# A change to a kernel

A Trainium2 kernel in raw Bass. Each change is traced through the code before it is run; then its result is given, and at the end why.

## The inputs

From the reference program:

~~~python
kernel_name = 'mk_gnn_ffn_d2_gnn_r16_ad7b88'
~~~

The reference program's inputs, by name, type and shape:

~~~text
x: float32 [6250, 256]
src: int32 [100000]
dst: int32 [100000]
edge_weight: float32 [100000]
L0_gnn_W: float32 [256, 256]
L0_gnn_bias: float32 [256]
L0_gnn_gamma: float32 [256]
L0_gnn_beta: float32 [256]
L0_ffn_attention_mask: float32 [8, 1, 1, 256]
L0_ffn_wr: float32 [256, 1]
L0_ffn_br: float32 [1]
L0_ffn_w1: float32 [256, 1024]
L0_ffn_b1: float32 [1024]
L0_ffn_w2: float32 [1024, 256]
L0_ffn_b2: float32 [256]
L1_gnn_W1: float32 [256, 256]
L1_gnn_b1: float32 [256]
L1_gnn_W2: float32 [256, 256]
L1_gnn_b2: float32 [256]
L1_gnn_eps: float32 [1]
L1_gnn_offset: float32 [256]
L1_gnn_scale: float32 [256]
L1_ffn_Wr: float32 [256, 8]
L1_ffn_br: float32 [8]
L1_ffn_ln_g: float32 [8, 256]
L1_ffn_ln_b: float32 [8, 256]
L1_ffn_W1: float32 [8, 256, 1024]
L1_ffn_b1: float32 [8, 1024]
L1_ffn_W2: float32 [8, 1024, 256]
L1_ffn_b2: float32 [8, 256]
~~~

## The kernel

This version passes the check below. Parts that the changes do not touch are left out, as marked.

~~~python
from contextlib import ExitStack, contextmanager
import concourse.bass as bass
from concourse import mybir
ALU = mybir.AluOpType
ACT = mybir.ActivationFunctionType
AX = mybir.AxisListType
F32 = mybir.dt.float32
I32 = mybir.dt.int32
U32 = mybir.dt.uint32
F32R = mybir.dt.float32r
BF16 = mybir.dt.bfloat16
P = 128
# ... lines 13 to 18 left out
EP = 125
EJ = E // EP
GC = 20
NG = EJ // GC
EG = 5
BLK = 6 * GC
NBLK = -(-EJ // BLK)
RUN = 8
TP, TB = 50, 25
RUNS_D = -(-(GC * EP + NT * (RUN - 1)) // (RUN * P))
SLOT_C = RUNS_D * RUN
BIG = 8192
CHUNKS = -(-(E + NT * (RUN - 1)) // P)
SLOTS = CHUNKS + NT - 1
TRASH = P * CHUNKS
RECORDS = TRASH + RUNS_D * P * RUN
# ... lines 35 to 43 left out
NE = 8
# ... lines 45 to 52 left out
assert EP * EJ == E and NG * GC == EJ and RUNS_D * RUN * P < BIG and CHUNKS % GSEM == 0 and SLOTS % GB == 0 and RING % GSEM == 0 and NT % GROUP == 0 and GROUPS % 2 == 1
LN_EPS = 1e-5
assert E + NT * (RUN - 1) <= NT * GB * P and CHUNKS <= NT * GB and NT - 1 < RING
assert STEPS - 1 >= NT and GB * (STEPS - 1) >= (GB + 1) * (NT - 1)
assert RUN == 8 and P == 128 and RUNS_D <= 4 and NG <= P and NG % EG == 0 and NT <= TP == 2 * TB and NBLK <= 7 and BLK <= P
# ... lines 58 to 75 left out
def build(nc, x, src, dst, edge_weight, g0_w, g0_bias, g0_gamma, g0_beta, f0_wr_in, f0_br, f0_w1, f0_b1_in, f0_w2, f0_b2_in,
          g1_w1, g1_b1, g1_w2, g1_b2, g1_eps, g1_offset, g1_scale, m_wr, m_br, m_g, m_b, m_w1, m_b1, m_w2, m_b2, out):
    dram = lambda name, shape, dt=F32: nc.dram_tensor(name, shape, dt, kind="Internal").ap()
# ... lines 79 to 89 left out
    with ctx:
        def sem(name):
            return ctx.enter_context(nc.semaphore(name))
        def sb(name, shape, dt=F32, at=None):
            return (at or ctx).enter_context(nc.sbuf_tensor(name, shape, dt))
        s = Steps(nc.vector, sem("vector_step"))
        dma_open = sem("indirect_dma_open")
        psum = ctx.enter_context(nc.psum_tensor("psum", [P, 8, BANK], F32))
        X = sb("X", [P, NT + 1, D])
        ident = sb("ident", [P, P])
        columns = sb("columns", [P, P])
        before = sb("before", [P, P])
# ... lines 102 to 146 left out
            steps(dve.tensor_tensor(spread, of[:, :, 1], of[:, :, 4], ALU.subtract))
            steps(dve.scalar_tensor_tensor(spread, spread, 0.25, spread, ALU.mult, ALU.mult))
            steps(dve.tensor_tensor(var, of[:, :, 2], of[:, :, 5], ALU.add))
            steps(dve.scalar_tensor_tensor(var, var, 1.0 / D, spread, ALU.mult, ALU.add))
        def row_moments(dve, steps):
            moments_of(dve, steps, slice(0, NT))
        var_ready, root_ready = sem("var_ready"), sem("root_ready")
        def row_rstd(dve, steps, eps, n):
            dve.tensor_scalar(rstd[:], moments[:, :, 1], eps, None, ALU.add).then_inc(var_ready, 1)
            dve.wait_ge(root_ready, n)
            steps(dve.reciprocal(rstd[:], rstd[:]))
        def row_root(act, n):
            act.wait_ge(var_ready, n)
            act.activation(rstd[:], rstd[:], ACT.Sqrt).then_inc(root_ready, 1)
        def normalise_tile(dve, to, rows, t):
            return dve.tensor_scalar(to, row(rows, t), moments[:, bass.ds(t, 1), 0], rstd[:, bass.ds(t, 1)],
                                     ALU.subtract, ALU.mult)
# ... lines 164 to 169 stand in the diff
            chunk_hot = at_early("chunk_hot", [P, 2, SLOTS], F32, 4 * SLOTS)
            rows = at_early("rows", [P, 7, 2 * P], F32, 6 * SLOTS)
            field_ints = at_early("field_ints", [P, 2, 4 * P], I32, 6 * SLOTS + 14 * P)
            src_i = here("src_i", [P, EJ], I32)
            dst_i = here("dst_i", [P, EJ], I32)
            fields = here("fields", [P, 2, EJ])
            code, w_e = fields[:, 0, :], fields[:, 1, :]
            tile_b = here("tile_b", [P, EJ], BF16)
            tile_i = code.bitcast(I32)
            hot = here("hot", [P, TP, EJ], BF16)
            in_group = here("in_group", [P, EJ])
            group_of = here("group_of", [P, NBLK, NG])
            earlier = here("earlier", [P, BLK])
            ranker, ranker_f = here("ranker", [P, P], BF16), here("ranker_f", [P, P])
            ones_b = here("ones_b", [P, 1], BF16)
            off_edges = here("off_edges", [P, 1])
            col_total = here("col_total", [P, NBLK, TP])
# ... lines 187 to 198 left out
            slot_columns = here("slot_columns", [P, 6, SLOT_COLUMNS])
            slot_rank, slot_tile_f, ring_no, slot_lo, slot_hi, slot_row = (slot_columns[:, f, :] for f in range(6))
            chunk_of_slot = here("chunk_of_slot", [P, SLOT_COLUMNS])
            slot_rows = here("slot_rows", [3 * SLOT_COLUMNS, P], I32)
            shift = here("shift", [P, NT + 1])
            edges = here("edges", [P, 2 * (NT + 1)])
            spread = here("spread", [P, EG, 2 * (NT + 1)])
            slot_no = here("slot_no", [P, SLOT_COLUMNS])
            run_no = here("run_no", [P, RUNS_D])
            over = here("over", [P, EJ])
            passed = over[:, 0:SLOT_COLUMNS * NT].rearrange("p (k t) -> p k t", t=NT)
            passed_of = over[:, SLOT_COLUMNS * NT:2 * SLOT_COLUMNS * NT].rearrange("p (k t) -> p k t", t=NT)
            ring_start = here("ring_start", [P, CHUNKS // RING])
            moved = here("moved", [P, EG, RUNS_D])
            place = here("place", [P, NG, RUNS_D], I32)
            slot_i, row_i, high_i, column_i = (here(w, [P, 2, GC], I32) for w in ("slot_i", "row_i", "high_i", "column_i"))
            to_row = here("to_row", [P, 2, GC, P])
# ... lines 216 to 222 stand in the diff
            minus_mean = here("minus_mean", [P, NT])
            small_i = value[:].rearrange("p u j f c -> p (u j f c)").bitcast(I32)[:, 0:2 * P + NBLK * NG]
            zero = to_row[:].rearrange("p u j q -> p (u j q)")
            words = 2 * RECORDS // P
            by_row = records.rearrange("(r f) -> r f", f=2)
            src_in, rest_in = sem("src_in"), sem("dst_and_weight_in")
            x_loaded = sem("x_loaded")
            pads_set = sem("pads_set")
            iota_done = sem("iota_done")
            zero_set = sem("zero_set")
            records_clear = sem("records_clear")
            consts_done, hot_done = sem("consts_done"), sem("hot_done")
            counts_made, counts_kept = sem("counts_made"), sem("counts_kept")
            COLUMN_TOTALS, SAME_GROUP, GROUP_TOTALS, SUMS_OVER_GROUPS, RANKED_TILES, FIRSTS, BASES = 1, 2, 3, 5, 7, 8, 9
            COLUMNS_KEPT, GROUPS_KEPT, RUNS_KNOWN = 1, 2, 3
            hi_kept, lo_kept, bases_moved = sem("base_hi_kept"), sem("base_lo_kept"), sem("bases_moved")
            map_ready, map_turned, map_kept = sem("map_ready"), sem("map_turned"), sem("map_kept")
            map_moved, map_in, bounds_spread = sem("map_moved"), sem("map_in"), sem("slot_bounds_spread")
            tiles_ordered = sem("tiles_ordered")
            RANKS_KNOWN, FIRSTS_KNOWN = 1, 2
            spread_ready, edges_spread, placed = sem("spread_ready"), sem("edges_spread"), sem("placed")
            ranked, slots_read = sem("ranked"), sem("slots_read")
            to_row_ready = sem("to_row_ready")
            permuted, across_kept, turned, rec_kept = (sem(w) for w in ("permuted", "across_kept", "records_turned", "rec_kept"))
# ... lines 247 to 253 stand in the diff
                return psum[0:TP, 4 + b // 4, b % 4 * BLK:b % 4 * BLK + columns_of(b)]
            def chunk_groups(k):
# ... lines 256 to 263 stand in the diff
                return range(first, min(NT, first + XN_PER)) if g >= XN_FROM else range(0)
            @block.sync
            def _(sp):
                sp.dma_start(src_i[0:EP, :], src.rearrange("(p j) -> p j", j=EJ)).then_inc(src_in, 16)
                sp.dma_start(dst_i[0:EP, :], dst.rearrange("(p j) -> p j", j=EJ)).then_inc(rest_in, 16)
                sp.dma_start(w_e[0:EP], edge_weight.rearrange("(p j) -> p j", j=EJ)).then_inc(rest_in, 16)
                sp.wait_ge(pads_set, 1)
                sp.dma_start(X[:, 0:NT - 1, :], by_node(x)).then_inc(x_loaded, 16)
                sp.dma_start(X[0:NLAST, NT - 1, :], x[(NT - 1) * P:N, :]).then_inc(x_loaded, 16)
                sp.wait_ge(zero_set, 1)
                sp.dma_start(records.rearrange("(q c) -> q c", q=P), zero[:, 0:words]).then_inc(records_clear, 16)
                sp.wait_ge(hi_kept, 2)
                sp.dma_start(hot[EP:EP + 1, :, :], base_hi[0:TP, :]).then_inc(bases_moved, 16)
                sp.wait_ge(lo_kept, 2)
                sp.dma_start(hot[EP + 1:EP + 2, :, :], base_lo[0:TP, :]).then_inc(bases_moved, 16)
                for t in range(NT):
                    sp.wait_ge(xn_ready, t + 1)
                    sp.dma_start(table[0][t * P:(t + 1) * P, :], xn[:, t % 4, :]).then_inc(stored[t % 4], 16)
                sp.wait_ge(map_kept, 1)
# ... lines 283 to 289 left out
                for u in range(2):
                    sp.wait_ge(scattered[u], 16 * RUNS_D * (NG // 2))
                for u in range(4):
                    sp.wait_ge(stored[u], 16 * (NT // 4 + (u < NT % 4)))
                sp.wait_ge(map_in, 64)
            @block.gpsimd
            def _(pool):
                pool.memset(zero, 0.0).then_inc(zero_set, 1)
                pool.iota(small_i[:, 0:P], [[1, P]], base=0, channel_multiplier=0).then_inc(iota_done, 1)
                pool.iota(small_i[:, P:P + 1], [[0, 1]], base=0, channel_multiplier=1).then_inc(iota_done, 1)
                pool.iota(small_i[:, P + 8:P + 8 + SLOT_COLUMNS], [[P, SLOT_COLUMNS]], base=0, channel_multiplier=1).then_inc(iota_done, 1)
                pool.iota(small_i[:, P + 16:P + 16 + RUNS_D], [[P, RUNS_D]], base=0, channel_multiplier=1).then_inc(iota_done, 1)
                pool.iota(small_i[:, 2 * P:2 * P + NBLK * NG], [[-BLK, NBLK], [GC, NG]], base=0, channel_multiplier=-1).then_inc(iota_done, 1)
                pool.iota(tile_i, [[-1, EJ]], base=0, channel_multiplier=GC).then_inc(iota_done, 1)
                pool.wait_ge(records_clear, 16)
                def scatter(g):
                    if g % EG == 0:
                        pool.wait_ge(placed, g // EG + 1)
                    pool.wait_ge(rec_kept, g + 1)
                    if g >= 1:
                        pool.wait_ge(scattered[(g - 1) % 2], 16 * RUNS_D * ((g - 1) // 2 + 1))
                    pool.sem_inc(dma_open, 1)
# ... lines 312 to 318 stand in the diff
            def _(dve):
                dve.memset(X[:, NT - 1:NT + 1, :], 0.0).then_inc(pads_set, 1)
                dve.wait_ge(iota_done, 6)
                s(dve.tensor_copy(columns[:], small_i[:, 0:P]))
                s(dve.tensor_copy(part[:], small_i[:, P:P + 1]))
                s(dve.memset(ones_b[:], 1.0))
                s(dve.memset(hot[0:EP, NT:TP, :], 0.0))
                s(dve.tensor_copy(slot_no[:], small_i[:, P + 8:P + 8 + SLOT_COLUMNS]))
                s(dve.tensor_copy(run_no[:], small_i[:, P + 16:P + 16 + RUNS_D]))
                s(dve.tensor_scalar(ident[:], columns[:], part[:, 0:1], None, ALU.is_equal))
                s(dve.tensor_scalar(before[:], columns[:], part[:, 0:1], None, ALU.is_gt))
                s(dve.memset(ones[:], 1.0))
                s(dve.tensor_scalar(last_nodes[:], part[:], float(NLAST), None, ALU.is_lt))
                group_v = group_of[:].rearrange("p b g -> p (b g)")
                s(dve.tensor_copy(group_v, small_i[:, 2 * P:2 * P + NBLK * NG]))
                s(dve.tensor_scalar(over[:, 0:NBLK * NG], group_v, float(1 - GC), None, ALU.is_ge))
                s(dve.scalar_tensor_tensor(group_v, group_v, 0.0, over[:, 0:NBLK * NG],
                                           ALU.is_le, ALU.mult))
                s(dve.tensor_copy(in_group[0:NG, :], tile_i[0:NG, :]))
                s(dve.tensor_scalar(over[0:NG, :], in_group[0:NG, :], float(1 - GC), None, ALU.is_ge))
# ... lines 339 to 341 left out
                s(dve.scalar_tensor_tensor(ranker_f[:], ident[:], float(BIG), before[:], ALU.mult, ALU.add))
                s(dve.tensor_scalar(off_edges[:], part[:], float(EP), None, ALU.is_ge))
# ... lines 344 to 351 left out
                s(dve.tensor_scalar(tile_i[0:EP, :], src_i[0:EP, :], 7, None, ALU.logical_shift_right))
                s(dve.tensor_copy(tile_b[0:EP, :], tile_i[0:EP, :]))
                for t in range(NT):
                    dve.tensor_scalar(hot[0:EP, t, :], tile_b[0:EP, :], float(t), None, ALU.is_equal).then_inc(hot_done, 1)
# ... lines 356 to 362 left out
                s(dve.tensor_scalar(src_i[0:EP, :], src_i[0:EP, :], P - 1, None, ALU.bitwise_and))
                s(dve.scalar_tensor_tensor(code[0:EP, :], dst_i[0:EP, :], float(P), src_i[0:EP, :], ALU.mult, ALU.add))
# ... lines 365 to 373 left out
                s(dve.tensor_scalar(padded_i[0:NG, :], total[0:NG, 0:NT], float(RUN - 1), None, ALU.add))
# ... lines 375 to 378 left out
                dve.tensor_scalar(run_slot[0:NG, 0:NT], first_run[0:NG, :], float(RUN), None, ALU.mult).then_inc(counts_kept, 1)
                dve.wait_ge(counts_kept, RUNS_KNOWN)
                dve.wait_ge(counts_made, SUMS_OVER_GROUPS)
                s(dve.tensor_scalar(tile_size_wide[0:NT, :], psum[0:NT, 3, 64:64 + P], float(RUN - 1), None, ALU.add))
                s(dve.scalar_tensor_tensor(size_order[0:NT, :], psum[0:NT, 3, 0:NT], 64.0, columns[0:NT, 0:NT], ALU.mult, ALU.add))
                s(dve.scalar_tensor_tensor(own_order[0:NT, :], psum[0:NT, 3, 64:65], 64.0, part[0:NT, :], ALU.mult, ALU.add))
                s(dve.tensor_scalar(smaller[0:NT, :], size_order[0:NT, :], own_order[0:NT, 0:1], 0.0, ALU.is_lt, ALU.add,
                                    accum_out=rank[0:NT, :]))
                dve.tensor_scalar(rank_hot[0:NT, :], columns[0:NT, 0:NT], rank[0:NT, 0:1], None, ALU.is_equal).then_inc(tiles_ordered, 1)
                dve.wait_ge(tiles_ordered, RANKS_KNOWN)
                dve.wait_ge(counts_made, RANKED_TILES)
                s(dve.tensor_copy(size_of_rank[:, 0:NT], psum[:, 3, 192:192 + NT]))
                s(dve.tensor_copy(rank_tile_f[:, 0:NT], psum[:, 3, 256:256 + NT]))
                s(dve.tensor_tensor_scan(end_of_rank[:, 0:NT], ones[:, 0:NT], size_of_rank[:, 0:NT], 0.0, ALU.mult, ALU.add))
                s(dve.tensor_tensor(first_of_rank[:, 0:NT], end_of_rank[:, 0:NT], size_of_rank[:, 0:NT], ALU.subtract))
                s(dve.scalar_tensor_tensor(smaller[0:NT, :], rank_hot[0:NT, :], 1.0, first_of_rank[0:NT, 0:NT], ALU.mult, ALU.mult,
                                           accum_out=tile_first[0:NT, :]))
                dve.tensor_scalar(first_wide[0:NT, :], ident[0:NT, 0:NT], tile_first[0:NT, 0:1], None, ALU.mult).then_inc(tiles_ordered, 1)
                dve.wait_ge(hi_kept, 2)
                dve.wait_ge(counts_made, BASES)
# ... lines 399 to 404 stand in the diff
                s(dve.tensor_tensor(edges[0:NG, NT + 2:2 * NT + 2], shift[0:NG, 1:NT + 1], shift[0:NG, 0:NT], ALU.subtract))
                def spread_edges(k):
                    n = chunk_groups(k)
                    dve.tensor_tensor(spread[0:NG, 0:n, :], edges[0:NG, :].unsqueeze(1).to_broadcast([NG, n, 2 * (NT + 1)]),
                                      ident[0:NG, EG * k:EG * k + n].unsqueeze(2).to_broadcast([NG, n, 2 * (NT + 1)]),
                                      ALU.mult).then_inc(spread_ready, 1)
                def place_runs(k):
                    n = chunk_groups(k)
                    dve.wait_ge(edges_spread, k + 1)
                    of = psum[:, 7, 0:n * 2 * (NT + 1)].rearrange("p (g e) -> p g e", g=n)
                    four = [P, n, RUNS_D, NT + 1]
                    reached = over[:, 0:n * RUNS_D * (NT + 1)].rearrange("p (g d t) -> p g d t", g=n, d=RUNS_D)
                    s(dve.tensor_tensor(reached, of[:, :, 0:NT + 1].unsqueeze(2).to_broadcast(four),
                                        run_no[:].unsqueeze(1).unsqueeze(3).to_broadcast(four), ALU.is_le))
                    s(dve.tensor_tensor(reached, reached, of[:, :, NT + 1:2 * (NT + 1)].unsqueeze(2).to_broadcast(four), ALU.mult))
                    s(dve.tensor_reduce(moved[:, 0:n, :], reached, AX.X, ALU.add))
                    dve.scalar_tensor_tensor(place[:, EG * k:EG * k + n, :], run_no[:].unsqueeze(1).to_broadcast([P, n, RUNS_D]), float(RUN),
# ... lines 422 to 425 left out
                def order_slots():
                    s(dve.tensor_copy(end_i[:], end_of_rank[:, 0:NT]))
                    s(dve.tensor_scalar(end_i[:], end_i[:], 7, None, ALU.logical_shift_right))
                    s(dve.tensor_tensor(last_slot[:], end_i[:], columns[:, 0:NT], ALU.add))
# ... lines 430 to 435 left out
                    s(dve.tensor_tensor(passed, slot_no[:].unsqueeze(2).to_broadcast(wide), last_slot[:].unsqueeze(1).to_broadcast(wide), ALU.is_gt))
                    s(dve.tensor_reduce(slot_rank, passed, AX.X, ALU.add))
                    for f in range(3):
                        s(dve.tensor_tensor(passed_of, passed, rise[:, f, :].unsqueeze(1).to_broadcast(wide), ALU.mult))
# ... lines 440 to 448 left out
                    s(dve.tensor_scalar(ring_start[:], columns[:, 1:1 + rings], float(RING), None, ALU.mult))
                    s(dve.tensor_tensor(past_ring, chunk_of_slot[:].unsqueeze(2).to_broadcast([P, SLOT_COLUMNS, rings]),
                                        ring_start[:].unsqueeze(1).to_broadcast([P, SLOT_COLUMNS, rings]), ALU.is_ge))
# ... lines 452 to 454 left out
                    for h in range(2):
# ... lines 456 to 458 left out
                        s(dve.tensor_scalar(in_slot[:, of], lo, part[:, 0:1], None, ALU.is_le))
                        s(dve.scalar_tensor_tensor(in_slot[:, of], hi, part[:, 0:1], in_slot[:, of], ALU.is_gt, ALU.mult))
                        s(dve.tensor_scalar(chunk_hot[:, 0, of], first, part[:, 0:1], None, ALU.is_equal))
                        s(dve.tensor_scalar(chunk_hot[:, 1, of], first, float(P), part[:, 0:1], ALU.add, ALU.is_equal))
                def read_slots(g):
                    u = g % 2
                    dve.wait_ge(ranked, g + 1)
                    dve.tensor_reduce(slot_i[0:EP, u, :], psum[0:EP, 2 * u:2 * u + 2, 0:GC * TB].rearrange("p b (j t) -> p j b t", t=TB),
                                      AX.XY, ALU.max).then_inc(slots_read, 1)
                for g in range(NG):
                    u = g % 2
                    if u == 0:
                        read_slots(g)
                        read_slots(g + 1)
                        dve.wait_ge(slots_read, g + 2)
                        dve.tensor_scalar(row_i[0:EP], slot_i[0:EP], 3, P - 1, ALU.logical_shift_right, ALU.bitwise_and)
                        s(dve.tensor_scalar(high_i[0:EP], slot_i[0:EP], 7, 3 * RUN, ALU.logical_shift_right, ALU.bitwise_and))
# ... lines 476 to 482 stand in the diff
                                      to_column[0:EP, u, :, :].unsqueeze(1).to_broadcast([EP, 2, GC, SLOT_C]),
                                      fields[0:EP, :, g * GC:(g + 1) * GC].unsqueeze(3).to_broadcast([EP, 2, GC, SLOT_C]), ALU.mult)
                    for q in range(ROW_PIECES):
# ... lines 486 to 492 stand in the diff
                        place_runs(g // EG + 1)
                    if g == NT // STATS_PER - 1:
                        row_moments(dve, s)
                        dve.tensor_scalar(rstd[:], moments[:, :, 1], 1e-5, None, ALU.add).then_inc(var_ready, 1)
                    if g == NT // STATS_PER + 1:
                        dve.wait_ge(root_ready, 1)
                        s(dve.reciprocal(rstd[:], rstd[:]))
                        dve.scalar_tensor_tensor(minus_mean[:], moments[:, :, 0], -1.0, rstd[:], ALU.mult, ALU.mult).then_inc(scale_ready, 1)
                order_slots()
            @block.scalar
            def _(act):
                act.wait_ge(counts_made, BASES)
                act.copy(base_hi[0:TP, 0:4 * BLK], psum[0:TP, 4, 0:4 * BLK]).then_inc(hi_kept, 1)
                act.copy(base_hi[0:TP, 4 * BLK:EJ], psum[0:TP, 5, 0:EJ - 4 * BLK]).then_inc(hi_kept, 1)
                for g in range(NG):
# ... lines 508 to 517 stand in the diff
                        act.wait_ge(scale_ready, 1)
                    for t in tiles_in(g):
                        if t >= 4:
                            act.wait_ge(stored[t % 4], 16 * (t // 4))
                        act.activation(xn[:, t % 4, :], row(X, t), ACT.Identity, bias=minus_mean[:, t:t + 1],
                                       scale=rstd[:, t:t + 1]).then_inc(xn_ready, 1)
                act.wait_ge(map_turned, 1)
                act.copy(slot_rows[:], psum[0:3 * SLOT_COLUMNS, 7, 0:P]).then_inc(map_kept, 1)
            @block.tensor
            def _(pe):
                for t in range(NT):
                    pe.wait_ge(hot_done, t + 1)
                    for b in range(NBLK):
                        ins = pe.matmul(psum[0:columns_of(b), 0, b * 64 + t:b * 64 + t + 1], hot[0:EP, t, b * BLK:b * BLK + columns_of(b)],
                                        ones_b[0:EP, :], start=True, stop=True)
                ins.then_inc(counts_made, 1)
                pe.wait_ge(consts_done, 1)
                pe.matmul(psum[0:BLK, 1, 0:BLK], in_group[0:NG, 0:BLK], in_group[0:NG, 0:BLK], start=True, stop=True).then_inc(counts_made, 1)
# ... lines 536 to 550 left out
                for b in range(NBLK):
                    n = columns_of(b)
                    pe.matmul(base_bank(b), col_total[0:n, b, :], earlier[0:n, 0:n], start=True, stop=False)
                    ins = pe.matmul(base_bank(b), run_slot[0:NG, :], in_group[0:NG, b * BLK:b * BLK + n], start=False, stop=True)
                ins.then_inc(counts_made, 1)
                def edges_of(k):
                    n = chunk_groups(k)
                    pe.wait_ge(spread_ready, k + 1)
                    if k >= 1:
                        pe.wait_ge(placed, k)
                    pe.matmul(psum[:, 7, 0:n * 2 * (NT + 1)], ones[0:NG, :], spread[0:NG, 0:n, :].rearrange("p g e -> p (g e)"),
                              start=True, stop=True).then_inc(edges_spread, 1)
                def rank(g):
                    if g >= 2:
                        pe.wait_ge(slots_read, g - 1)
                    for b in range(2):
                        ins = pe.matmul(psum[:, 2 * (g % 2) + b, 0:GC * TB].rearrange("p (j t) -> p t j", t=TB), ranker[0:EP + 2, :],
                                        hot[0:EP + 2, b * TB:(b + 1) * TB, g * GC:(g + 1) * GC], start=True, stop=True)
# ... lines 569 to 577 stand in the diff
                rank(1)
                for g in range(NG):
                    u = g % 2
                    if u == 0 and g + 2 < NG:
# ... lines 582 to 588 stand in the diff
                        ins = pe.matmul(sums_of(u), value[0:EP, u, j, :, :].rearrange("p f c -> p (f c)"), to_row[0:EP, u, j, :],
                                        start=j == 0, stop=j == GC - 1)
                    ins.then_inc(permuted, 1)
                    if g % EG == 0 and g // EG + 1 < NG // EG:
                        edges_of(g // EG + 1)
                    if g >= 1:
                        turn(g - 1)
                turn(NG - 1)
                pe.wait_ge(map_ready, 1)
                pe.transpose(psum[0:3 * SLOT_COLUMNS, 7, 0:P], slot_columns[:, 0:3, :].rearrange("p f k -> p (f k)"), ident[:]).then_inc(map_turned, 1)
# ... lines 599 to 604 stand in the diff
                                            ident[:, 0:n], start=True, stop=True)
                    ins.then_inc(bounds_spread, 1)
        A = sb("A", [P, 2 * UNITS, D], at=graph)
        complete = sb("complete", [1, STEPS], at=graph)
        finished = sb("finished", [1, STEPS + 1], at=graph)
        finish_tile = sb("finish_tile", [1, STEPS], I32, at=graph)
        def edge_fields(scope, name):
            return (sb(name + "source", [P, CHUNKS], I32, at=scope), sb(name + "local", [P, SLOTS], at=scope), sb(name + "weight", [P, SLOTS], at=scope))
        HB = HM // P
        norm_scope = ctx.enter_context(ExitStack())
        later_fields = -(-nc.sbuf_base // 32) * 32
        later_field = lambda name, columns, dt, before: nc.alloc_sbuf_tensor_at("e1_" + name, [P, columns], dt, offset=later_fields + 4 * before)
        later = (later_field("source", CHUNKS, I32, 0), later_field("local", SLOTS, F32, CHUNKS), later_field("weight", SLOTS, F32, CHUNKS + SLOTS))
        first_here = lambda what, shape, dt=F32: sb("f0_" + what, shape, dt, norm_scope)
        f0_first = first_here("w1", [P, KD * HB * P])
        f0_first_lo = nc.alloc_sbuf_tensor_at("f0_w1_lo", [P, KD * HB * P], F32R, offset=nc.sbuf_base - 4 * KD * HB * P)
        node_stats = sb("node_stats", [P, KD, NT + 1, 6], at=norm_scope)
        assert nc.sbuf_base >= later_fields + 4 * (CHUNKS + 2 * SLOTS)
# ... lines 623 to 628 left out
        class EdgeFields:
            def __init__(self, here):
                self.code_i, self.local_i = field_ints[:, 0, :], field_ints[:, 1, :]
                self.rows_in = [sem("rows_in0"), sem("rows_in1")]
                self.turned, self.slots_turned = sem("fields_turned"), sem("slots_turned")
# ... lines 634 to 649 left out
            def turn(self, pe):
                for b in range(7):
# ... lines 652 to 654 left out
                    ins = pe.transpose(psum[:, b // 4, b % 4 * P:b % 4 * P + n], rows[0:n, b, 0:2 * P:2], ident[0:n, 0:n])
                    if b in (3, 6):
                        ins.then_inc(self.turned, 1)
# ... lines 658 to 666 left out
            def make(self, dve):
                code_i, local_i = self.code_i, self.local_i
                for h, (start, end) in enumerate(self.halves(CHUNKS)):
                    dve.wait_ge(self.turned, h + 1)
# ... lines 671 to 687 left out
        class FinishedTile:
            def __init__(self, here, name):
                self.rows = here("rows", [P, D])
                self.staged, self.turned = sem(name + "staged"), sem(name + "tile_turned")
            def stage(self, act, k, t):
                wait(act, self.turned, k)
                act.copy(self.rows[:], row(A, t)).then_inc(self.staged, 1)
            def turn(self, pe, k, bank_free, times):
                wait(pe, bank_free, times)
                pe.wait_ge(self.staged, k + 1)
                for i in range(KD):
                    ins = pe.transpose(psum[:, 7, i * P:(i + 1) * P], self.rows[:, i * P:(i + 1) * P], ident[:])
                ins.then_inc(self.turned, 1)
        class NodeRows:
            def __init__(self, here):
# ... lines 703 to 706 left out
                self.xt_out, self.across, self.across_out = (sem("g0_" + w) for w in ("xt_out", "across", "across_out"))
# ... lines 708 to 712 left out
            def keep_turned(self, act, k):
                act.wait_ge(self.tile.turned, k + 1)
                act.copy(self.xt[:].rearrange("p k n -> p (k n)"), psum[:, 7, 0:D]).then_inc(self.xt_out, 1)
            def first_product(self, pe, k):
# ... lines 717 to 722 left out
                ins.then_inc(self.across, 1)
            def count(self, dve, k, t):
                dve.wait_ge(self.across, k + 1)
# ... lines 726 to 733 left out
            def keep_across(self, act, k, t):
                act.wait_ge(self.counted, k + 1)
                act.sem_inc(dma_open, 1)
                act.copy(row(A, t), psum[:, 7, D:2 * D]).then_inc(self.across_out, 1)
        class GraphTiles:
# ... lines 739 to 775 left out
            def keep_turned(self, act, k):
                act.wait_ge(self.tile.turned, k + 1)
                act.copy(self.xt[:].rearrange("p k n -> p (k n)"), psum[:, 7, 0:D]).then_inc(self.xt_out, 1)
# ... lines 779 to 854 left out
            def turn_normal(self, pe, k):
                pe.wait_ge(self.normal_ready, k + 1)
                wait(pe, self.normal_out, k)
                for i in range(KD):
                    ins = pe.transpose(psum[:, self.BANK_OF, i * P:(i + 1) * P], self.normal[:, i * P:(i + 1) * P], ident[:])
                ins.then_inc(self.normal_turned, 1)
            def keep_normal_turned(self, act, k):
                act.wait_ge(self.normal_turned, k + 1)
                wait(act, self.scored, k)
                act.copy(self.normal_t[:], psum[:, self.BANK_OF, 0:D]).then_inc(self.normal_out, 1)
# ... lines 865 to 885 left out
        def aggregate(rows, name, through_mlp, source, local, weight):
# ... lines 887 to 889 left out
            with ExitStack() as scope, nc.Block() as block:
                here = lambda what, shape, dt=F32: sb(name + what, shape, dt, scope)
# ... lines 892 to 951 left out
                def _(dve):
                    def make_routes(n, g):
                        for j in range(g * GSEM, (g + 1) * GSEM):
                            ins = dve.tensor_scalar(route[:, (n * GB + j) % (GB + GSEM), :], columns[:], local[:, n * GB + j:n * GB + j + 1],
                                                    weight[:, n * GB + j:n * GB + j + 1], ALU.is_equal, ALU.mult)
# ... lines 957 to 1012 left out
                def _(pe):
# ... lines 1014 to 1018 left out
                    for n in range(STEPS):
                        u = n % 2
                        for g in range(GROUPS_OF):
# ... lines 1022 to 1026 left out
                            _, at = nc.values_load_multi_w_load_instructions(
                                slot_ring[0:1, first:first + GSEM], engines=(mybir.EngineType.PE,), min_val=0, max_val=RING - 1,
                                skip_runtime_bounds_check_because="the ring's places are below its size")
                            for j in range(g * GSEM, (g + 1) * GSEM):
# ... lines 1031 to 1033 left out
                                ins = pe.matmul(sums_of(c), route[:, c % (GB + GSEM), :], row(got, at[j % GSEM]), start=True, stop=True)
# ... lines 1035 to 1114 left out
        assert f0_w1.shape[1] == HM
        token_scope = ctx.enter_context(ExitStack())
        with nc.Block() as block:
            here = lambda what, shape, dt=F32: sb("f0_" + what, shape, dt, token_scope)
# ... lines 1119 to 1147 left out
            normal, turned, kept = sem("ln1_normal"), sem("ln1_turned"), sem("ln1_kept")
# ... lines 1149 to 1170 left out
            class TopK:
                PRODUCTS = 12
                def __init__(self):
                    of = lambda what, shape, dt=F32: here("topk_" + what, shape, dt)
# ... lines 1175 to 1190 left out
                def search(self, dve, s):
# ... lines 1192 to 1203 left out
                    def find(keys, T, at):
                        wide = [P, DIGITS, NT]
                        for d in range(4):
                            unit = float(16 ** (3 - d))
                            s(dve.tensor_scalar(cand[:], columns[:, 1:1 + DIGITS], unit, T[:, 0:1], ALU.mult, ALU.add))
                            s(dve.tensor_tensor(self.reached[:], keys[:].unsqueeze(1).to_broadcast(wide),
                                                cand[:].unsqueeze(2).to_broadcast(wide), ALU.is_ge))
                            dve.tensor_reduce(hits[:], self.reached[:], AX.X, ALU.add).then_inc(counted, 1)
                            dve.wait_ge(counted_all, at + d + 1)
# ... lines 1213 to 1220 left out
                    s(dve.tensor_scalar(equal[:], hi[:], self.T_hi[:, 0:1], None, ALU.is_equal))
# ... lines 1222 to 1224 left out
                    s(dve.tensor_scalar(equal[:], lo[:], self.T_lo[:, 0:1], None, ALU.is_equal))
# ... lines 1226 to 1254 left out
            def _(pe):
                def turn_back(p):
                    pe.wait_ge(active, KD * (1 + -(-p // PER_STEP)))
                    wait(pe, summed, p - 1)
                    for j, t in enumerate(tiles_in(p)):
                        for k in range(KD):
                            ins = pe.transpose(psum[:, BACK[p % 2], j * D + k * P:j * D + (k + 1) * P], A[:, t, k * P:(k + 1) * P], ident[:])
                    ins.then_inc(back, 1)
                def turn(p):
                    pe.wait_ge(normal, tiles_in(p).stop)
                    wait(pe, kept, p)
                    for j in range(len(tiles_in(p))):
                        for k in range(KD):
                            ins = pe.transpose(psum[:, FORTH, j * D + k * P:j * D + (k + 1) * P], normal_of(p)[:, j, k * P:(k + 1) * P], ident[:])
                    ins.then_inc(turned, 1)
# ... lines 1270 to 1327 left out
            def _(act):
# ... lines 1329 to 1336 left out
                def keep_turned(p):
                    act.wait_ge(turned, p + 1)
                    act.copy(pair_of(A, p), psum[:, FORTH, 0:len(tiles_in(p)) * D].rearrange("p (j d) -> p j d", d=D)).then_inc(kept, 1)
                def round_x(m):
                    act.wait_ge(kept, m + 1)
                    wait(act, hid, HB * (m - 1))
                    act.copy(by_tile(xt_hi[:, m % 2, :, :]), unit_of(m)).then_inc(x_hi_ready, 1)
                def hidden(n, m):
                    wait(act, made, 2 * (m - 1))
                    for q in range(4):
# ... lines 1347 to 1354 left out
                        act.copy(ht_hi[:, m % 2, of], ht[:, of]).then_inc(h_hi, 1)
# ... lines 1356 to 1365 left out
                def keep_made(m):
                    act.wait_ge(x_ready, m + 1)
                    for j in range(2):
                        scale_rows(m, j)
                        act.wait_ge(made, 2 * m + (j + 1))
                        act.copy(A[:, 2 * m + j, :], psum[:, MADE + j, 0:D]).then_inc(made_out, 1)
                        for i in turns_behind(m, j):
                            keep_turned(i)
                act.copy(w1_hi[:], w1[:]).then_inc(high, 1)
# ... lines 1375 to 1384 left out
                act.copy(w2_hi[:], w2[:]).then_inc(high, 1)
                act.copy(b2_hi[:], b2[:]).then_inc(high, 1)
                act.copy(ones_r[:], ones[0:2, :]).then_inc(high, 1)
# ... lines 1388 to 1413 left out
            def _(dve):
# ... lines 1415 to 1456 left out
                def normalise(p):
                    wait(dve, turned, p - 1)
# ... lines 1459 to 1522 left out
        sb("later_fields", [P, -(-(later_fields - nc.sbuf_base) // 4) + CHUNKS + 2 * SLOTS], at=field_scope)
# ... lines 1524 to 1530 left out
        with ExitStack() as scope, nc.Block() as block:
            here = lambda what, shape, dt=F32: sb("e_" + what, shape, dt, scope)
            def loaded_and_low(what, shape):
                loaded = here(what, shape)
                offset = nc.sbuf_base - 4 * shape[1] * shape[2]
                return loaded, nc.alloc_sbuf_tensor_at("e_" + what + "_lo", shape, F32R, offset=offset)
# ... lines 1537 to 1551 left out
            def early(what, shape, dt=F32):
                size = 2 if dt is BF16 else 4
                for n in shape[1:]:
                    size *= n
                at, routing_at[0] = routing_at[0], routing_at[0] + (size + 31) // 32 * 32
                assert routing_at[0] <= inner_end
                return nc.alloc_sbuf_tensor_at("r_" + what, shape, dt, offset=at)
            C = 2 * NT
# ... lines 1560 to 1568 left out
            at = early("at", [P, C, NE])
# ... lines 1570 to 1588 left out
            turned, x_ready = sem("e_turned"), sem("e_x_ready")
# ... lines 1590 to 1595 left out
            def rounds(engine, start, work, loop=None):
                def at(n, u, left):
# ... lines 1598 to 1603 left out
                for n in range(start, 2):
                    work(at(n, n % 2, 4))
                with (loop or engine.Fori)(1, pairs + (PEELED - 2)) as i:
                    for u in range(2):
                        work(at(2 * i + u, u, 4))
                for r in range(4):
                    work(at(2 * pairs + (2 * PEELED - 4 + r), r % 2, 4 - r))
# ... lines 1611 to 1645 left out
            def _(pool):
# ... lines 1647 to 1671 left out
                pool.tensor_copy(columns_b[:], columns[:]).then_inc(prepared, 1)
# ... lines 1673 to 1679 left out
                wide = lambda of: of[:].unsqueeze(2).to_broadcast([P, NT, NE])
# ... lines 1681 to 1691 left out
            def _(pe):
                def work(part):
                    if part(2):
# ... lines 1695 to 1697 left out
                        for k in range(KD):
                            for j in range(2):
                                ins = pe.transpose(psum[:, 7 * u, k * MT + j * P:k * MT + (j + 1) * P],
                                                   rows[:, u, j, k * P:(k + 1) * P], ident[:])
                        ins.then_inc(turned, 1)
# ... lines 1703 to 1737 left out
                pe.matmul(psum[0:1, 7, 0:P], exp_f[:], ident[:], start=True, stop=True).then_inc(ranked, 1)
# ... lines 1739 to 1754 left out
            def _(dve):
# ... lines 1756 to 1758 left out
                def work(part):
# ... lines 1760 to 1773 left out
                    if part(2):
# ... lines 1775 to 1778 left out
                        dve.wait_ge(turned, m + 1)
                        wait(dve, hid, HB * (m - 1))
                        wait(dve, x_ready, m)
                        dve.tensor_copy(share_of[:, bass.ds(2 * m, 2)].unsqueeze(2), rows[:, u, :, D:D + NE][:, :, one])
# ... lines 1783 to 1802 left out
                numbers = columns[:, 0:NE].unsqueeze(1).to_broadcast([P, NT, NE])
                wide = lambda a: a.unsqueeze(2).to_broadcast([P, NT, NE])
                s(dve.tensor_tensor(logit[:], scores[:, 0:NT, :], router_bias[:].unsqueeze(1).to_broadcast([P, NT, NE]), ALU.add))
                def best(k, scores):
                    s(dve.tensor_reduce(top[:, :, k], scores[:], AX.X, ALU.max))
                    s(dve.tensor_tensor(picked[:], scores[:], wide(top[:, :, k]), ALU.is_equal))
                    s(dve.scalar_tensor_tensor(picked[:], picked[:], -float(NE), numbers, ALU.mult, ALU.add))
                    s(dve.tensor_reduce(pick[:], picked[:], AX.X, ALU.min))
                    s(dve.tensor_scalar(pick[:], pick[:], float(NE), None, ALU.add))
                    s(dve.tensor_tensor(hot[:, :, k, :], numbers, wide(pick[:]), ALU.is_equal))
# ... lines 1813 to 1836 left out
                for h in range(2):
                    s(dve.tensor_tensor(at[:, h * NT:(h + 1) * NT, :], psum[:, 1 + h, 0:NT * NE].rearrange("p (c e) -> p c e", e=NE),
                                        upto[:, :, h * NT:(h + 1) * NT].rearrange("p e c -> p c e"), ALU.add))
                s(dve.tensor_tensor(at[:], at[:], hot[:].rearrange("p t k e -> p (t k) e"), ALU.mult))
                s(dve.tensor_reduce(slot_f[:], at[:], AX.X, ALU.add))
# ... lines 1842 to 1844 left out
                def high_hots(g, u):
                    for c in range(2 * GROUP):
                        ins = dve.tensor_scalar(is_hi[:, u, c, :], columns_b[:, 0:SC], slot_hi[:, bass.ds(g * (2 * GROUP) + c, 1)], None, ALU.is_equal)
                    ins.then_inc(is_hi_ready, 1)
                def hots(g, u, again):
# ... lines 1850 to 1852 left out
                    for c in range(2 * GROUP):
                        ins = dve.tensor_scalar(is_lo[:, u, c, :], columns_b[:], slot_lo[:, bass.ds(g * (2 * GROUP) + c, 1)], None, ALU.is_equal)
# ... lines 1855 to 1873 left out
                for j in range(2):
                    half = lambda of: of.rearrange("p (c j) -> p c j", j=2)[:, :, j]
                    s(dve.tensor_scalar(half(pad[:]), half(psum[:, 5, 0:SC]), 0.0, past_end[:, j:j + 1], ALU.is_equal, ALU.mult))
# ... lines 1877 to 1881 left out
            def _(act):
# ... lines 1883 to 1886 left out
                def work(part):
                    if part(1):
# ... lines 1889 to 1891 left out
                        for q in range(4):
# ... lines 1893 to 1899 left out
                            act.copy(ht_hi[:, u, of], ht[:, of]).then_inc(h_hi, 1)
                    if part(2):
# ... lines 1902 to 1904 left out
                        act.copy(w1_hi[:, u, :], w1[:, u, :]).then_inc(w1_hi_ready, 1)
# ... lines 1906 to 1908 left out
                    if part(1):
# ... lines 1910 to 1912 left out
                        act.copy(w2_hi[:, u, :], w2[:, u, :]).then_inc(w2_hi_ready, 1)
# ... lines 1914 to 1930 left out
def kernel(x, src, dst, edge_weight, L0_gnn_W, L0_gnn_bias, L0_gnn_gamma, L0_gnn_beta, L0_ffn_attention_mask, L0_ffn_wr,
# ... lines 1932 to 1939 left out
    def weight_blocks(a):
        a = np.asarray(a)
        return a.reshape(NE, -1, P, a.shape[2]).transpose(0, 2, 1, 3)
# ... lines 1943 to 1954 left out
    args = {name: nc.dram_tensor("in_" + name, a.shape, mybir.dt.from_np(a.dtype), kind="ExternalInput").ap()
# ... lines 1956 to 1960 left out
~~~

## The check

Each version is built for the chip and then run in the instruction-level simulator with its race detector on. The run must end, and the outputs must be finite and agree with the reference within bounds. A version can fail by a data race, a semaphore race, a deadlock, NaN or inf, wrong values, a read of memory that it has not written, or a refusal by the build. The simulator fills memory that was never written with NaN and refuses most reads of bytes that still belong to an earlier tile.

## Change 1, to the kernel above

~~~diff
--- before.py
+++ after.py
@@ -164,6 +164,7 @@
         graph = ctx.enter_context(ExitStack())
         with ExitStack() as scope, nc.Block() as block:
             here = lambda name, shape, dt=F32: sb(name, shape, dt, scope)
+            ROW_PIECES, RECS, STATS_PER, XN_FROM, XN_PER = 4, 4, 7, 9, 2
             early = -(-(nc.sbuf_base + 18 * 4 * D) // 32) * 32
             at_early = lambda name, shape, dt, before: nc.alloc_sbuf_tensor_at(name, shape, dt, offset=early + 4 * before)
             in_slot = at_early("in_slot", [P, SLOTS], F32, 3 * SLOTS)
@@ -216,7 +217,8 @@
             to_column = here("to_column", [P, 2, GC, SLOT_C], BF16)
             value = here("value", [P, 2, GC, 2, SLOT_C])
             across = here("across", [2 * SLOT_C, 2, P])
-            rec = here("rec", [P, 2, RUNS_D, RUN, 2])
+            rec = here("rec", [P, RECS, RUNS_D, RUN, 2])
+            numbers = psum[:, 4, 0:P]
             xn = here("xn", [P, 4, D])
             tile_size_wide, tile_wide = xn[:, 0, 0:P], xn[:, 0, P:2 * P]
             size_order, rank_hot, smaller, first_wide = (xn[:, 1, 64 * i:64 * i + NT] for i in range(4))
@@ -247,7 +249,6 @@
             scattered = [sem("scattered0"), sem("scattered1")]
             scale_ready, xn_ready = sem("x_scale_ready"), sem("xn_ready")
             stored = [sem(f"xn_stored{u}") for u in range(4)]
-            ROW_PIECES, STATS_PER, XN_FROM, XN_PER = 4, 7, 9, 2
             def columns_of(b):
                 return min(BLK, EJ - b * BLK)
             def base_bank(b):
@@ -256,8 +257,10 @@
                 return min(EG, NG - EG * k)
             def sums_of(u):
                 return psum[0:2 * SLOT_C, 5 + u, 0:P]
+            def turned_of(u):
+                return psum[:, 5 + u, P:P + 2 * SLOT_C]
             def bounds_of(f, h):
-                bank, at = (((0, 0), (1, 0)), ((2, 0), (3, 0)), ((5, 0), (6, 0)))[f][h]
+                bank, at = (((0, 0), (1, 0)), ((2, 0), (3, 0)), ((4, 0), (7, P)))[f][h]
                 return psum[:, bank, at:at + min(BANK, SLOTS - h * BANK)]
             def tiles_in(g):
                 first = max(0, g - XN_FROM) * XN_PER
@@ -312,7 +315,7 @@
                     for d in range(RUNS_D):
                         pool.indirect_dma_start(
                             by_row, bass.IndirectOffsetOnAxis(ap=place[:, g, d:d + 1].bitcast(U32), axis=0),
-                            rec[:, g % 2, d, :, :].rearrange("p i f -> p (i f)"), None).then_inc(scattered[g % 2], 16)
+                            rec[:, g % RECS, d, :, :].rearrange("p i f -> p (i f)"), None).then_inc(scattered[g % 2], 16)
                 for g in range(NG):
                     scatter(g)
             @block.vector
@@ -399,6 +402,7 @@
                 for bank, n in ((4, 4 * BLK), (5, EJ - 4 * BLK)):
                     at = slice((bank - 4) * 4 * BLK, (bank - 4) * 4 * BLK + n)
                     dve.tensor_tensor(base_lo[0:TP, at], psum[0:TP, bank, 0:n], base_hi[0:TP, at], ALU.subtract).then_inc(lo_kept, 1)
+                s(dve.tensor_copy(numbers, columns[:]))
                 s(dve.tensor_tensor(shift[0:NG, 0:NT], psum[0:NG, 2, 64:64 + NT], run_slot[0:NG, 0:NT], ALU.subtract))
                 s(dve.tensor_copy(edges[0:NG, 1:NT + 1], upto_run[0:NG, :]))
                 s(dve.tensor_copy(edges[0:NG, NT + 1:NT + 2], shift[0:NG, 0:1]))
@@ -476,7 +480,7 @@
                         s(dve.scalar_tensor_tensor(column_i[0:EP], slot_i[0:EP], RUN - 1, high_i[0:EP], ALU.bitwise_and, ALU.bitwise_or))
                         s(dve.tensor_tensor(to_column[0:EP].rearrange("p u j c -> p (u j) c"),
                                             column_i[0:EP].rearrange("p u j -> p (u j)").unsqueeze(2).to_broadcast([EP, 2 * GC, SLOT_C]),
-                                            columns[0:EP, 0:SLOT_C].unsqueeze(1).to_broadcast([EP, 2 * GC, SLOT_C]), ALU.is_equal))
+                                            numbers[0:EP, 0:SLOT_C].unsqueeze(1).to_broadcast([EP, 2 * GC, SLOT_C]), ALU.is_equal))
                     if g >= 2:
                         dve.wait_ge(permuted, g - 1)
                     dve.tensor_tensor(value[0:EP, u, :, :, :].rearrange("p j f c -> p f j c"),
@@ -486,7 +490,7 @@
                         of = slice(q * GC // ROW_PIECES, (q + 1) * GC // ROW_PIECES)
                         shape = [EP, GC // ROW_PIECES, P]
                         dve.tensor_tensor(to_row[0:EP, u, of, :], row_i[0:EP, u, of].unsqueeze(2).to_broadcast(shape),
-                                          columns[0:EP, :].unsqueeze(1).to_broadcast(shape), ALU.is_equal).then_inc(to_row_ready, 1)
+                                          numbers[0:EP].unsqueeze(1).to_broadcast(shape), ALU.is_equal).then_inc(to_row_ready, 1)
                     if g % EG == 0 and g // EG + 1 < NG // EG:
                         spread_edges(g // EG + 1)
                     if g % EG == 2 and g // EG + 1 < NG // EG:
@@ -508,10 +512,10 @@
                     act.wait_ge(permuted, g + 1)
                     act.copy(across[:, g % 2, :], sums_of(g % 2)).then_inc(across_kept, 1)
                     act.wait_ge(turned, g + 1)
-                    if g >= 2:
-                        act.wait_ge(scattered[g % 2], 16 * RUNS_D * (g // 2))
-                    act.copy(rec[:, g % 2, :, :, :].rearrange("p d i f -> p f (d i)"),
-                             psum[:, 4, 0:2 * SLOT_C].rearrange("p (f c) -> p f c", f=2)).then_inc(rec_kept, 1)
+                    if g >= RECS:
+                        act.wait_ge(scattered[g % 2], 16 * RUNS_D * ((g - RECS) // 2 + 1))
+                    act.copy(rec[:, g % RECS, :, :, :].rearrange("p d i f -> p f (d i)"),
+                             turned_of(g % 2).rearrange("p (f c) -> p f c", f=2)).then_inc(rec_kept, 1)
                     if g == NT // STATS_PER - 1:
                         row_root(act, 1)
                     if g == XN_FROM:
@@ -569,9 +573,7 @@
                     ins.then_inc(ranked, 1)
                 def turn(g):
                     pe.wait_ge(across_kept, g + 1)
-                    if g >= 1:
-                        pe.wait_ge(rec_kept, g)
-                    pe.transpose(psum[:, 4, 0:2 * SLOT_C], across[:, g % 2, :], ident[0:2 * SLOT_C, 0:2 * SLOT_C]).then_inc(turned, 1)
+                    pe.transpose(turned_of(g % 2), across[:, g % 2, :], ident[0:2 * SLOT_C, 0:2 * SLOT_C]).then_inc(turned, 1)
                 edges_of(0)
                 pe.wait_ge(bases_moved, 32)
                 rank(0)
@@ -582,7 +584,7 @@
                         rank(g + 2)
                         rank(g + 3)
                     if g >= 2:
-                        pe.wait_ge(across_kept, g - 1)
+                        pe.wait_ge(rec_kept, g - 1)
                     for j in range(GC):
                         if j % (GC // ROW_PIECES) == 0:
                             pe.wait_ge(to_row_ready, ROW_PIECES * g + j * ROW_PIECES // GC + 1)
@@ -599,6 +601,8 @@
                 for h in range(2):
                     for f in range(3):
                         to = bounds_of(f, h)
+                        if (f, h) == (2, 1):
+                            pe.wait_ge(map_kept, 1)
                         for k in range(4 * h, min(SLOT_COLUMNS, 4 * h + 4)):
                             n = min(P, SLOTS - k * P)
                             ins = pe.matmul(to[:, (k - 4 * h) * P:(k - 4 * h) * P + n], slot_columns[:, 3 + f, k:k + 1].to_broadcast([P, P]),
~~~

### Trace

1. The hunks in order.
 - Hunk 1 moves the constants up and adds `RECS = 4`.
 - Hunk 2 gives `rec` 4 slots and adds the view `numbers = psum[:, 4, 0:P]`.
 - Hunk 3 drops the old constants line.
 - Hunk 4 adds `turned_of(u)` in bank 5+u at columns P to P+2*SLOT_C. It also moves the third bounds pair to (4,0) and (7,P).
 - Hunk 5 makes the scatter read `rec[:, g % RECS]`.
 - Hunk 6 has the vector engine copy `columns` into `numbers`.
 - Hunks 7 and 8 read `numbers` for `to_column` and `to_row`.
 - Hunk 9 changes the scalar engine's wait on `scattered` and its PSUM source.
 - Hunk 10 drops `rec_kept` from `turn` and changes its target.
 - Hunk 11 makes the product wait on `rec_kept` instead of `across_kept`.
 - Hunk 12 adds a `map_kept` wait before bounds (2,1).

2. Names and shapes. `ROW_PIECES` and `RECS` are bound before `rec`, and the closures read them later. `numbers` is [P, P] fp32. `numbers[0:EP].unsqueeze(1)` has the shape of the old `columns[0:EP, :].unsqueeze(1)`. `turned_of` gives [P, 2*SLOT_C], which rearranges as before. With RUNS_D at most 4, its end column is at most 128+64, inside the bank.

3. Space. `rec` grows by two slots of RUNS_D*RUN*2*4 bytes: 384 bytes at RUNS_D = 3 and 512 at most. Several buffers are left out, so no exact total can be formed. The growth is small. The `at_early` offsets hang on `nc.sbuf_base` at the head of the scope, which nothing moved. Their span lies over the large `hot`, well before `rec`.

4. Who writes `numbers` before its first read? The new `s(dve.tensor_copy(numbers, columns[:]))` covers all 128 partitions and 128 columns. It is a 4-byte write to PSUM from the vector engine, which is legal. It is wrapped in `s`, as are the many same-engine producers here, and several more `s` steps precede the group loop. Values 0 to 127 are exact.

5. Does that copy overwrite the base table in bank 4 too early? Its readers are the scalar engine's two `base_hi` copies and the vector engine's `base_lo` subtractions. `dve.wait_ge(hi_kept, 2)` stands before the subtractions, so the scalar reads are over. `counts_made >= BASES` closes the tensor engine's writes. The bank 4 subtraction precedes the copy on the vector queue, with the bank 5 subtraction between them. No wait separates this write-after-read. The Trainium skill's PSUM page says the queue is strict FIFO, and its VectorE page that the next op does not start until the pipe is empty. Its warning concerns a read after a write, where the later op sees stale bytes. Here the earlier op only reads the overwritten bytes, and its inputs are consumed before the pipe drains. The order holds, though it rests on the engine rather than on a semaphore.

6. Are the new operands legal? `to_column` takes `column_i` from SBUF and `numbers` from PSUM. `to_row` takes `row_i` and `numbers`. Each has one PSUM tensor input, within the limit of one. Outputs go to SBUF.

7. Does another engine touch bank 4 during the loop? `rank` writes banks 0 to 3, `sums_of` and `turned_of` banks 5 and 6, and `edges_of` bank 7. The scalar engine now reads only banks 5 and 6 for records, since its old bank 4 read is gone. The next bank 4 write is bounds (2,0), behind `pe.wait_ge(map_ready, 1)`. The increment for that wait is in lines left out, but the transpose of `slot_columns` depends on `order_slots`, which the vector engine runs after the last `to_row`.

8. Trips through banks 5 and 6.
 - g=0: sums(0) goes into bank 5. The scalar engine waits permuted 1, copies to across[0] and raises across_kept to 1.
 - g=1: sums(1) goes into bank 6, then turn(0) waits across_kept 1 and writes bank 5 at column P. The scalar engine copies it to rec[0] and raises rec_kept to 1.
 - g=2: `rec_kept >= 1`, then sums(2) with `start` into bank 5. The turned data of group 0 has been read, and the scalar engine's earlier read of sums(0) precedes that copy. Then turn(1) writes bank 6.
 - g=20: `rec_kept >= 19` means groups 0 to 18 are kept. sums(20) uses bank 5, last read by record 18. turn(19) uses bank 6 after across_kept 20.
 - Last: turn(NG-1) writes bank 6 after across_kept NG, when the scalar engine has already read record NG-2 in bank 5. These are different banks.

9. Can the tensor and scalar engines meet in one bank? While sums(g+1) fills its bank, the scalar engine can read only sums(g) in the other, because record g-1 is behind the wait for rec_kept g. While turn(g) writes bank g%2, the scalar engine is past across g and waits on turned g+1. No collision.

10. Do the `has_written` clears hurt? The PSUM page says `first_mm` clears a whole bank's bits but keeps the data. turn(g-1) comes after sums(g) is complete and goes into the other bank, whose own sum finished a trip earlier. No open group loses its bits.

11. Does dropping `across_kept` lose anything? rec_kept g-1 comes after the scalar engine's across copy of group g-2 in its program order, and that record needs turn(g-2), which itself waited on across_kept g-1. For the write to `across[g%2]` at trip g, the scalar engine has already waited turned g-1 at trip g-2, so the old reader is done.

12. Record slots. At g=4 the scalar engine writes rec[0] and waits scattered[0] >= 16*RUNS_D*1, which is group 0. At g=5 it waits scattered[1] for group 1. At g=20 it waits 16*RUNS_D*9, that is groups 0, 2, up to 16. Could group 18's partial increments stand in for group 16's? `scatter(18)` waits for group 17, and `scatter(17)` waits for all of group 16, so no later increment starts until the threshold is full.

13. Can this wait in a circle? Product g needs record g-2, which needs turn(g-2), issued at trip g-1. That record needs scatter(g-6), and scatters need `placed`. At g=11, record 9 needs scatter 5, which needs placed 2 from `place_runs(1)` at g=2. That needs `edges_of(1)`, issued at g=0. Everything points backwards.

14. Bounds. (7,P) needs SLOTS-512 to fit in 384 columns. NBLK <= 7 gives EJ <= 840 and E <= 105000. With NT <= 50, CHUNKS <= 824 and SLOTS <= 873, so at most 361 columns, ending at 489. The map transpose holds bank 7 columns 0 to P, and the scalar engine reads them. `pe.wait_ge(map_kept, 1)` precedes the bank 7 write. The scalar copy needs only the earlier `map_turned`, so no cycle. For h=1 the tensor engine writes banks 1, 3 and 7 while the vector engine reads 0, 2 and 4. The vector waits are left out. The increment still follows each h, and the last product of h=1 is still f=2.

15. Weighing. No fault follows from the printed lines. The riskiest new access is the vector write of `numbers` over the base table. `dve.wait_ge(hi_kept, 2)` and the queue's order close it. Next is the reuse of banks 5 and 6, closed by `pe.wait_ge(rec_kept, g - 1)`. What remains is the unseen space total and the same-queue write after read. The forecast is a pass.

Verdict before the run: it passes the check (chance of passing: 88 in 100).

### Result

The version failed with a data race.

~~~text
RaceCondition: Single-core race (core 0)
WRITE(psum) without proper synchronization with prior op READ(psum) which is DVE instruction #151, but this WRITE is only synchronized with DVE instructions through #150.
Prior Instruction I-890 : DVE TensorTensor wait:S[counts_made]>=9 out=[dt.bfloat16@dst_i_set:[[1600, 50], [1, 480]]] in=[dt.float32@psum_set+2048:[[4096, 50], [1, 480]], dt.bfloat16@src_i_set:[[1600, 50], [1, 480]]] op=AluOpType.subtract  update:S[base_lo_kept]++1
Current Instruction I-892 : DVE TensorCopy out=[dt.float32@psum_set+2048:[[4096, 128], [1, 128]]] in=[dt.float32@columns_set:[[128, 128], [1, 128]]]  update:S[vector_step]++1
~~~

## Trying a fix

Step 5 met this pair and accepted queue order: I-890 is the bank 4 `base_lo` subtraction (DVE #151), I-892 the copy into `numbers`, covered only through #150. The repair must wait for both `lo_kept` increments, since 1 would leave the second unordered.

~~~diff
--- before.py
+++ after.py
@@ -403,4 +403,5 @@
                     at = slice((bank - 4) * 4 * BLK, (bank - 4) * 4 * BLK + n)
                     dve.tensor_tensor(base_lo[0:TP, at], psum[0:TP, bank, 0:n], base_hi[0:TP, at], ALU.subtract).then_inc(lo_kept, 1)
+                dve.wait_ge(lo_kept, 2)
                 s(dve.tensor_copy(numbers, columns[:]))
                 s(dve.tensor_tensor(shift[0:NG, 0:NT], psum[0:NG, 2, 64:64 + NT], run_slot[0:NG, 0:NT], ALU.subtract))
~~~

The two subtractions raise `lo_kept` to exactly 2 before the wait on the same queue, so the read of bank 4 is complete when `numbers` is written, and no circle arises. The sync engine's own wait for 2 is unaffected. The scalar reads of the base table are closed by `hi_kept`. The reused banks 5 and 6, the four record slots and the moved bounds recount cleanly; a fault hidden in lines left out is the remaining risk. Chance of passing: 87 in 100.

The patched version passed the check.

The run confirms the added wait: both `lo_kept` increments come from vector instructions already issued, and the wait closes the pair reported. It does not show that the count must be 2, as the try says. The copy writes only bank 4, which the first subtraction reads, while the second reads bank 5, so the second need not be ordered before the copy. A count of 1 was not run. The patched version was not run on a chip. The patch cures the fault and keeps every part of change 1.

## Why change 1 failed

The rule comes from the message: in this check a vector-engine write over bytes that an earlier vector compute instruction reads needs a wait that covers that reader's completion, directly or through something ordered after it, or an explicit drain, and queue order alone does not count.

In the passing kernel bank 4's first overwriter was the tensor engine's `turn(0)`. It stood behind `pe.wait_ge(bases_moved, 32)`, whose second DMA follows `sp.wait_ge(lo_kept, 2)`.

On a chip, not run: the vector queue is strict FIFO, and the VectorE page measures only stale reads after writes, removed by one intervening op; the bank 5 subtraction intervenes here. Harm looks unlikely but is not settled.

The trace in hindsight. Step 5 named the exact pair and then closed it: "The order holds, though it rests on the engine rather than on a semaphore." It took the pipeline flush as an ordering that the race detector would credit. The same VectorE page adds that a next op that is not held starts earlier, and that the flush is no data-visibility fence.

The printed code showed the convention. Vector instructions that signal another semaphore get an explicit vector wait before a dependent one: `dve.wait_ge(counts_kept, RUNS_KNOWN)`, `dve.wait_ge(tiles_ordered, RANKS_KNOWN)`, `dve.wait_ge(slots_read, g + 2)`. The two `lo_kept` subtractions had none until the patched version added it.

Step 4 leaned on `s` for the later reads of `numbers`, but `s` does nothing for the unwrapped subtractions before the copy. Step 15 then closed the access with `dve.wait_ge(hi_kept, 2)` and the queue's order, but that wait covers only the scalar engine's reads and the order is not credited. The arithmetic of steps 8, 12, 13 and 14 holds.

To carry over. When a new instruction overwrites PSUM that an earlier compute instruction on the same engine reads, find, before the write, a wait by that engine that covers the reader's completion, directly or through something ordered after it, or an explicit drain; this check does not credit queue order.
